# A change to a kernel

A Trainium2 kernel in Tile for eight cores. Each change is traced through the code before it is run; then its result is given, and at the end why.

## The inputs

From the reference program:

~~~python
kernel_name = 'mk_adj_resnorm_d1_adj_256_233329'
_drawn_inputs = setup_float32
def setup_float32(seed: int = 0):
    np.random.seed(seed)
    _w = jnp.asarray
    def _rec_inputs():
        import jax
        import jax.numpy as jnp
        _gk = jax.random.key(0)
        x = -0.0005207 + 1.001 * jax.random.normal(jax.random.fold_in(_gk, 1), (8, 2048, 256), jnp.float32)
        _a = jax.random.bernoulli(jax.random.fold_in(_gk, 2), 0.0078125, (8, 2048, 2048))
        _a = jnp.logical_or(_a, jnp.swapaxes(_a, -1, -2))
        _a = jnp.logical_or(_a, jnp.eye(2048, dtype=bool))
        _af = _a.astype(jnp.float32)
        _af = _af * jax.random.uniform(jax.random.fold_in(_gk, 3), (8, 2048, 2048), jnp.float32, 0.05, 1)
        adj = _af
        return x, adj
    x, adj = _rec_inputs()
    def _L0_gnn_setup():
        import math
        import jax, jax.numpy as jnp
        import numpy as np
        HIDDEN = 256
        HEADS = 8
        HEAD_DIM = HIDDEN // HEADS
        key = jax.random.key(0)
        ks = jax.random.split(key, 8)
        b, n = (2, 4096)
        node_state = jax.random.normal(ks[0], (b, n, HIDDEN), dtype=jnp.float32)
        adjacency = jax.random.uniform(ks[1], (b, n, n), dtype=jnp.float32)
        s = 1.0 / math.sqrt(HIDDEN)
        Wq = jax.random.uniform(ks[2], (HIDDEN, HIDDEN), jnp.float32, -s, s)
        Wk = jax.random.uniform(ks[3], (HIDDEN, HIDDEN), jnp.float32, -s, s)
        Wv = jax.random.uniform(ks[4], (HIDDEN, HIDDEN), jnp.float32, -s, s)
        Wo = jax.random.uniform(ks[5], (HIDDEN, HIDDEN), jnp.float32, -s, s)
        bo = jax.random.uniform(ks[6], (HIDDEN,), jnp.float32, -s, s)
        return {'node_state': node_state, 'adjacency': adjacency, 'Wq': Wq, 'Wk': Wk, 'Wv': Wv, 'Wo': Wo, 'bo': bo}
    _L0_gnn_all = _L0_gnn_setup()
    _L0_gnn_in = {k: v for k, v in _L0_gnn_all.items() if k in ('Wq', 'Wk', 'Wv', 'Wo', 'bo', )}
    del _L0_gnn_all
    return {
        "x": x,
        "adj": adj,
        "L0_gnn_Wq": _L0_gnn_in["Wq"],
        "L0_gnn_Wk": _L0_gnn_in["Wk"],
        "L0_gnn_Wv": _L0_gnn_in["Wv"],
        "L0_gnn_Wo": _L0_gnn_in["Wo"],
        "L0_gnn_bo": _L0_gnn_in["bo"],
    }
def setup_float32(seed=0):
    import zlib
    import numpy as np
    out = dict(_drawn_inputs(seed))
    spreads = {}
    factors = {}
    for name, (base, spread) in spreads.items():
        noise = np.random.default_rng([zlib.crc32(name.encode()), seed]).standard_normal(out[name].shape)
        drawn = base * np.exp(spread * noise) if base else spread * noise
        out[name] = jnp.asarray(drawn.astype(out[name].dtype))
    for name, factor in factors.items():
        out[name] = (out[name] * factor).astype(out[name].dtype)
    return out
def setup_inputs():
    return {k: jnp.asarray(v).astype(jnp.bfloat16) for k, v in setup_float32(0).items()}
~~~

## The kernel

This version passes the check below.

~~~python
from contextlib import ExitStack
import concourse.tile as tile
from concourse import bass, mybir
from concourse.masks import make_identity
F32 = mybir.dt.float32
BF16 = mybir.dt.bfloat16
ACTF = mybir.ActivationFunctionType
ALU = mybir.AluOpType
ENG = mybir.EngineType
N = 2048
D = 256
QB = 512
NCH = N // QB
NKB = 16
REC_LO, REC_HI = 2.0 ** -90, 2.0 ** 40
ADJ_HI = 2.0 ** 60
SCALE = 32.0 ** -0.5
GROUPS = [(0, 3), (3, 3), (6, 2)]
LAG = 4
LAG0 = 6
V_ACT = ()
EARLY = 18
SKIPS = ((5, 20), (9, 24), (13, 28))
NG = 18
BLOCKS = [(0, 0, 4), (1, 0, 4), (2, 0, 4), (3, 0, 2), (3, 2, 1), (3, 3, 1)]
LAST = len(BLOCKS) - 1
def input_shard_spec():
    b = ("core_a", "core_b", "hbm")
    return {"x": (b, None, None), "adj": (b, None, None)}
def kernel(tc: tile.TileContext, ins: dict, outs: list) -> None:
    nc = tc.nc
    x, adj = ins["x"], ins["adj"]
    out = outs[0]
    with ExitStack() as es:
        const = es.enter_context(tc.sbuf_pool(name="const", bufs=1))
        ms = es.enter_context(ExitStack())
        adjp = ms.enter_context(tc.sbuf_pool(name="adjp", bufs=2))
        pp = ms.enter_context(tc.sbuf_pool(name="pp", bufs=10))
        small = ms.enter_context(tc.sbuf_pool(name="small", bufs=2))
        pools = {}
        ident = const.tile([128, 128], BF16, name="ident")
        make_identity(nc, ident[:])
        V1 = const.tile([128, NKB, 8, 33], BF16, name="V1")
        nc.gpsimd.memset(V1[:, :, :, 32:33], 1.0)
        onesrow = const.tile([128, QB], BF16, name="onesrow")
        nc.vector.memset(onesrow[:], 1.0)
        bomat = const.tile([128, D], BF16, name="bomat")
        nc.gpsimd.memset(bomat[:], 0.0)
        eps = const.tile([128, 1], F32, name="eps")
        nc.gpsimd.memset(eps[:], 1e-5)
        eps6 = const.tile([128, 1], F32, name="eps6")
        nc.gpsimd.memset(eps6[:], 1e-6)
        RECS = const.tile([128, 16, 8, 1], F32, name="RECS")
        amax = const.tile([128, NCH, 8], F32, name="amax")
        good = const.tile([128, NG], BF16, name="good")
        flag = const.tile([1, 2], mybir.dt.int32, name="flag")
        xn = const.tile([128, NCH, 4, D], BF16, name="xn")
        wn = {}
        adjn = {}
        def load_x(c, eng=None):
            (eng or nc.sync).dma_start(out=xn[:, c, :, :], in_=x[0, c * QB:(c + 1) * QB, :].rearrange("(p t) c -> p t c", t=4))
        def load_w(nm):
            wn[nm] = const.tile([128, 2, D], BF16, name="wn" + nm)
            nc.sync.dma_start(out=wn[nm][:], in_=ins["L0_gnn_" + nm].rearrange("(a p) c -> p a c", p=128))
        def load_adj(qc, cs=range(4)):
            src = adj[0, qc * QB:(qc + 1) * QB, :].rearrange("(p t) k -> p t k", t=4)
            for c in cs:
                adjn[qc, c] = adjp.tile([128, 4, QB], BF16, name="adjn%d" % c, tag="adjn%d" % c)
                nc.sync.dma_start(out=adjn[qc, c][:], in_=src[:, :, c * QB:(c + 1) * QB])
        load_x(0, nc.scalar)
        load_w("Wq")
        load_w("Wk")
        load_x(1)
        load_w("Wv")
        load_adj(0, [0])
        load_x(2)
        load_adj(0, [1])
        load_x(3)
        load_adj(0, [2, 3])
        load_w("Wo")
        nc.sync.dma_start(out=bomat[0:1, :], in_=ins["L0_gnn_bo"][None, :])
        load_adj(1)
        wT = {}
        xT = const.tile([128, 2, N], BF16, name="xT")
        QT = [const.tile([128, N], BF16, name="QT%d" % g) for g in range(2)]
        KT = [const.tile([128, N], BF16, name="KT%d" % g) for g in range(2)]
        QZ = const.tile([128, 2, N], BF16, name="QZ")
        nc.gpsimd.memset(QZ[:], 0.0)
        adjT = {}
        step = [0, False]
        def copy(eng, dst, src):
            if eng == "act":
                nc.scalar.copy(dst, src)
            else:
                nc.vector.tensor_copy(out=dst, in_=src)
        def mtile(shape, dt):
            if step[1]:
                return pools["acc"].tile(shape, dt, name="acc", tag="acc")
            return pools["misc"].tile(shape, dt, name="m", tag="m")
        def weight_T(nm, eng="dve", ps=None):
            wT[nm] = const.tile([128, 2, D], BF16, name="wT" + nm)
            ps = mtile([128, 2 * QB], BF16) if ps is None else ps
            for a in range(2):
                for c in range(2):
                    nc.tensor.transpose(ps[:, c * D + a * 128: c * D + (a + 1) * 128], wn[nm][:, a, c * 128:(c + 1) * 128], ident[:])
            copy(eng, wT[nm][:].rearrange("p c d -> p (c d)"), ps[:, 0:QB])
        def x_T(c, eng="dve", ps=None):
            ps = mtile([128, 2 * QB], BF16) if ps is None else ps
            for a in range(2):
                for t in range(4):
                    nc.tensor.transpose(ps[:, a * QB + t * 128:a * QB + (t + 1) * 128], xn[:, c, t, a * 128:(a + 1) * 128], ident[:])
            copy(eng, xT[:, :, c * QB:(c + 1) * QB], ps[:].rearrange("p (a q) -> p a q", a=2))
        def proj_T(dst, nm, g, c, eng="dve", ps=None):
            ps = mtile([128, QB], F32) if ps is None else ps
            for a in range(2):
                nc.tensor.matmul(ps[:], wT[nm][:, a, g * 128:(g + 1) * 128], xT[:, a, c * QB:(c + 1) * QB],
                                 start=a == 0, stop=a == 1)
            copy(eng, dst[g][:, c * QB:(c + 1) * QB], ps[:])
            if dst is QT and g == 1:
                for j in range(2):
                    o = 64 + 32 * j
                    nc.sync.dma_start(out=QZ[o:o + 32, j, c * QB:(c + 1) * QB], in_=QT[1][o:o + 32, c * QB:(c + 1) * QB])
        def proj_V(g, c, eng="dve"):
            h0, nh = GROUPS[g]
            M = 32 * nh
            ps = mtile([128, 4, M], F32)
            for t in range(4):
                for a in range(2):
                    nc.tensor.matmul(ps[:, t, :], xT[:, a, c * QB + t * 128: c * QB + (t + 1) * 128],
                                     wT["Wv"][:, a, h0 * 32:h0 * 32 + M], start=a == 0, stop=a == 1)
            a = (V1[:, c * 4:c * 4 + 4, h0:h0 + nh, 0:32], ps[:].rearrange("p t (h d) -> p t h d", h=nh))
            if eng == "act":
                later.setdefault((step[0] + 1, "act"), []).append((0, copy, (eng,) + a))
            else:
                copy(eng, *a)
        def adj_T(qc, kp):
            if kp == 0:
                adjT[qc] = adjp.tile([128, NKB, QB], BF16, name="adjT")
            ps = mtile([128, 2, QB], BF16)
            for i in range(2):
                kb = kp * 2 + i
                c, t = kb // 4, kb % 4
                for qt in range(4):
                    nc.tensor.transpose(ps[:, i, qt * 128:(qt + 1) * 128],
                                        adjn[qc, c][:, qt, t:QB:4], ident[:])
            nc.vector.tensor_scalar(out=adjT[qc][:, kp * 2:kp * 2 + 2, :], in0=ps[:], scalar1=1e-6, scalar2=None,
                                    op0=ALU.add, op1=ALU.max, accum_out=amax[:, qc, kp:kp + 1])
        def warm(n):
            ps = mtile([128, QB], F32)
            for _ in range(n):
                nc.tensor.matmul(ps[:], onesrow[:, 0:128], onesrow[:], start=True, stop=True)
        slots = []
        first = {}
        for b, (c, t0, nt) in enumerate(BLOCKS):
            R = 4 // nt
            for g in range(3):
                first[b, g] = len(slots)
                slots += [(b, g, kb) for kb in range(0, NKB, R)]
        NS = len(slots)
        stile, ptile = {}, {}
        accs = {}
        attn_sb = {}
        def scores(i):
            b, g, kb = slots[i]
            c, t0, nt = BLOCKS[b]
            R, W = 4 // nt, nt * 128
            h0, nh = GROUPS[g]
            q0 = c * QB + t0 * 128
            s = pools["s"].tile([128, nh, R, W], F32, name="s", tag="s")
            for r in range(R):
                if g == 2:
                    for j in range(nh):
                        nc.tensor.matmul(s[:, j, r, :], KT[1][:, (kb + r) * 128:(kb + r + 1) * 128],
                                         QZ[:, j, q0:q0 + W], start=True, stop=True)
                    continue
                for j in range(nh):
                    f, o = (h0 + j) // 4, 32 * ((h0 + j) % 4)
                    nc.tensor.matmul(s[:, j, r, :], KT[f][o:o + 32, (kb + r) * 128:(kb + r + 1) * 128],
                                     QT[f][o:o + 32, q0:q0 + W], start=True, stop=True, tile_position=(o, 0))
            stile[i] = s
        def exp(i):
            b, g, kb = slots[i]
            nt = BLOCKS[b][2]
            nh = GROUPS[g][1]
            st = stile.pop(i)
            if i == NS - 1:
                ptile[i] = [pp.tile([128, nh, 2, nt * 128], BF16, name="p", tag="p") for _ in range(2)]
                for n, p in enumerate(ptile[i]):
                    nc.scalar.activation(p[:], st[:, :, 2 * n:2 * n + 2, :], ACTF.Exp, scale=SCALE)
                return
            p = pp.tile([128, nh, 4 // nt, nt * 128], BF16, name="p", tag="p")
            nc.scalar.activation(p[:].rearrange("p h r w -> p (h r w)"), st[:].rearrange("p h r w -> p (h r w)"),
                                 ACTF.Exp, scale=SCALE)
            ptile[i] = [p]
        def mult(i):
            b, g, kb = slots[i]
            c, t0, nt = BLOCKS[b]
            R, W = 4 // nt, nt * 128
            nh = GROUPS[g][1]
            R //= len(ptile[i])
            for n, p in enumerate(ptile[i]):
                k0 = kb + n * R
                a = adjT[c][:, k0:k0 + R, t0 * 128:t0 * 128 + W].unsqueeze(1).to_broadcast([128, nh, R, W])
                nc.vector.tensor_tensor(out=p[:], in0=p[:], in1=a, op=ALU.mult)
        def pv(i):
            b, g, kb = slots[i]
            nt = BLOCKS[b][2]
            R = 4 // nt
            h0, nh = GROUPS[g]
            hs, nhs, a = group_heads(b, g)
            if kb == 0 and h0 == hs:
                accs[b, a] = pools["misc" if b == LAST and g == 2 else "acc"].tile(
                    [128, nt, nhs, 33], F32, name="acc", tag="m" if b == LAST and g == 2 else "acc")
            acc = accs[b, a]
            ps = ptile.pop(i)
            for r in range(R):
                p, rp = ps[r * len(ps) // R], r % (R // len(ps))
                for j in range(nh):
                    for qt in range(nt):
                        nc.tensor.matmul(acc[:, qt, h0 - hs + j, :], p[:, j, rp, qt * 128:(qt + 1) * 128], V1[:, kb + r, h0 + j, :],
                                         start=(kb + r == 0 and h0 == hs and j == 0 and qt == 0), stop=kb + r == NKB - 1,
                                         skip_group_check=True)
        def group_heads(b, g):
            if b == LAST:
                return GROUPS[2] + (2,) if g == 2 else (0, 6, 0)
            return (0, 8, 0) if BLOCKS[b][2] == 1 else GROUPS[g] + (g,)
        def group_rec(b, g):
            c, t0, nt = BLOCKS[b]
            h0, nh, a = group_heads(b, g)
            nc.vector.reciprocal(RECS[:, c * 4 + t0:c * 4 + t0 + nt, h0:h0 + nh, :], accs[b, a][:, :, :, 32:33])
        def group_out(b, g):
            c, t0, nt = BLOCKS[b]
            h0, nh, a = group_heads(b, g)
            acc = accs.pop((b, a))
            if h0 == 0:
                attn_sb[b] = small.tile([128, nt, 8, 32], BF16, name="attn", tag="attn")
            rec = RECS[:, c * 4 + t0:c * 4 + t0 + nt, h0:h0 + nh, :]
            nc.vector.tensor_tensor(out=attn_sb[b][:, :, h0:h0 + nh, :], in0=acc[:, :, :, 0:32],
                                    in1=rec.to_broadcast([128, nt, nh, 32]), op=ALU.mult)
        def check_adj():
            ok = small.tile([128, NCH * 8], F32, name="oka", tag="oka")
            nc.vector.tensor_scalar(out=ok[:], in0=amax[:].rearrange("p c k -> p (c k)"), scalar1=ADJ_HI, scalar2=None, op0=ALU.is_le)
            nc.vector.tensor_reduce(out=good[:, 17:18], in_=ok[:], axis=mybir.AxisListType.X, op=ALU.min)
        def check_recs(t0, t1):
            n = (t1 - t0) * 8
            r = RECS[:, t0:t1, :, :].rearrange("p t h o -> p (t h o)")
            ok = small.tile([128, n], F32, name="ok", tag="ok")
            nc.vector.tensor_scalar(out=ok[:], in0=r, scalar1=REC_HI, scalar2=None, op0=ALU.is_le)
            both = good[:, 0:16] if n == 16 else ok[:]
            nc.vector.scalar_tensor_tensor(out=both, in0=r, scalar=REC_LO, in1=ok[:], op0=ALU.is_ge, op1=ALU.mult)
            if n > 16:
                nc.vector.tensor_reduce(out=good[:, 16:17], in_=ok[:], axis=mybir.AxisListType.X, op=ALU.min)
        attnT, ysb, mvs, rstds = {}, {}, {}, {}
        def attn_T(b):
            nt = BLOCKS[b][2]
            ps = mtile([128, 2, nt * 128], BF16)
            for t in range(nt):
                for a in range(2):
                    nc.tensor.transpose(ps[:, a, t * 128:(t + 1) * 128],
                                        attn_sb[b][:, t, a * 4:(a + 1) * 4, :].rearrange("p h d -> p (h d)"), ident[:])
            attnT[b] = small.tile([128, 2, nt * 128], BF16, name="attnT", tag="attnT")
            nc.vector.tensor_copy(out=attnT[b][:], in_=ps[:])
        def y_part(b, ts):
            c, t0, nt = BLOCKS[b]
            if b not in mvs:
                mvs[b] = small.tile([128, nt, 2], F32, name="mv", tag="mv")
                ysb[b] = small.tile([128, nt, D], F32, name="ysb", tag="ysb")
            ps = mtile([128, len(ts), D], F32)
            for n, t in enumerate(ts):
                nc.tensor.matmul(ps[:, n, :], ident[:], xn[:, c, t0 + t, :], start=True, stop=False)
                nc.tensor.matmul(ps[:, n, :], onesrow[:, 0:128], bomat[:], start=False, stop=False)
                for g in range(2):
                    nc.tensor.matmul(ps[:, n, :], attnT[b][:, g, t * 128:(t + 1) * 128], wT["Wo"][:, g, :],
                                     start=False, stop=g == 1)
            nc.vector.tensor_copy(out=ysb[b][:, ts[0]:ts[-1] + 1, :], in_=ps[:])
        sts = {}
        def ln_stats(b, t):
            sts[b, t] = small.tile([128, 6], F32, name="st", tag="st")
            nc.vector.bn_stats(out=sts[b, t][:], in_=ysb[b][:, t, :])
        def ln_aggr(b, t):
            nc.vector.bn_aggr(out=mvs[b][:, t, :], in_=sts.pop((b, t))[:])
        def ln_rstd(b):
            nt = BLOCKS[b][2]
            lnv = small.tile([128, nt], F32, name="lnv", tag="lnv")
            rstds[b] = small.tile([128, nt], F32, name="rstd", tag="rstd")
            nc.scalar.activation(lnv[:], mvs[b][:, :, 1], ACTF.Ln, bias=eps[:])
            nc.scalar.activation(rstds[b][:], lnv[:], ACTF.Exp, scale=-0.5)
        ress = {}
        def ln_apply(b, t):
            c, t0, nt = BLOCKS[b]
            if b not in ress:
                ress[b] = small.tile([128, nt * D + NG * (b == len(BLOCKS) - 1)], BF16, name="res", tag="res")
            res = ress[b]
            if b < len(BLOCKS) - 1:
                nc.vector.tensor_scalar(out=res[:, t * D:(t + 1) * D], in0=ysb[b][:, t, :], scalar1=mvs[b][:, t, 0:1],
                                        scalar2=rstds[b][:, t:t + 1], op0=ALU.subtract, op1=ALU.mult)
            else:
                yc = pp.tile([128, D], F32, name="yc", tag="p")
                nc.vector.tensor_scalar(out=yc[:], in0=ysb[b][:, t, :], scalar1=mvs[b][:, t, 0:1], scalar2=None, op0=ALU.subtract)
                nc.vector.tensor_scalar(out=res[:, 0:D], in0=yc[:], scalar1=rstds[b][:, t:t + 1], scalar2=None, op0=ALU.mult)
            if t < nt - 1:
                return
            last = b == len(BLOCKS) - 1
            W = nt * D + NG * last
            ev = adjp.tile([128, 8, W], BF16, name="every", tag="every")
            parts = [slice(0, 64), slice(64, 128)] if last else [slice(0, 128)]
            with tc.collective(replica_groups=[list(range(8))], shared_outs=[ev[:]], sems=len(parts)) as cc:
                for ps, recv in zip(parts, cc.sems):
                    cc.remote_dma_broadcast_einops(ev[ps], res[ps], remote_sem=recv, repeat="R p f -> S p R f")
                for ps, recv in zip(parts, cc.sems):
                    cc.wait_inc(recv, 16, acquire=[ev[ps]])
            for h, ps in enumerate(parts):
                dst = out[:, c * QB:(c + 1) * QB, :].rearrange("r (p t) c -> p r t c", t=4)[ps]
                eng = nc.scalar if h else nc.sync
                if nt == 1:
                    eng.dma_start(out=dst[:, :, t0, :], in_=ev[ps, :, 0:D])
                else:
                    for r in range(8):
                        eng.dma_start(out=dst[:, r, t0:t0 + nt, :], in_=ev[:, r, :].rearrange("p (t c) -> p t c", t=nt))
            if last:
                nc.vector.tensor_reduce(out=flag[0:1, 0:1], in_=ev[0:1, :, D:D + NG], axis=mybir.AxisListType.XY, op=ALU.min)
        tasks = []
        later = {}
        def task(due, ready, cost, fn, *a):
            tasks.append([due, ready, len(tasks), cost, fn, a])
        for c in range(1, 4):
            if c > 1:
                task(4 * c - 4, 0, 650, x_T, c)
                task(4 * c - 3, 0, 650, proj_T, KT, "Wk", 0, c)
        def vtask(due, cost, g, c, on_act):
            task(due, 0, 0 if on_act else cost, proj_V, g, c, "act" if on_act else "dve")
        for c in range(4):
            vtask(4 * c + LAG0 - 1, 600, 0, c, c in V_ACT)
        for kp in range(1, 8):
            task(2 * kp + sum(u <= 2 * kp + n for n, (u, v) in enumerate(SKIPS)), 0, 650, adj_T, 0, kp)
        f = first[0, 1]
        task(f - 5, 0, 650, proj_T, QT, "Wq", 1, 0)
        for c in range(4):
            task(f + 4 * c - (5 if c == 0 else 4), 0, 650, proj_T, KT, "Wk", 1, c)
            vtask(f + 4 * c + LAG - 2, 600, 1, c, False)
            vtask(first[0, 2] + 4 * c + LAG - 2, 450, 2, c, False)
        task(first[1, 0], 20, 480, weight_T, "Wo")
        for b in range(1, 4):
            c = BLOCKS[b][0]
            f = first[b, 0]
            for kp in range(8):
                R = 4 // BLOCKS[b][2]
                task(f + 2 * kp // R - 1, first[b - 1, 0] + LAG + 2, 610, adj_T, c, kp)
            for g in range(2):
                task(first[b, g] - 4, first[b - 1, 0] + LAG + 2, 610, proj_T, QT, "Wq", g, c)
        eng3 = {ENG.PE, ENG.Activation, ENG.DVE}
        with tc.manual_schedule(engines=eng3):
            nc.scalar.preload_act_table_set("natural_log_exp_and_others")
            with tc.psum_pool(name="pro", bufs=1) as pro:
                bank = {}
                for n in ("Wq", "xa", "xb", "Wk", "Qa", "Qb", "K", "K2"):
                    dt = F32 if n[0] in "QK" else BF16
                    bank[n] = pro.tile([128, QB if dt == F32 else 2 * QB], dt, name="pro_" + n)
                def fill(n):
                    for _ in range(n):
                        nc.tensor.matmul(bank["K2"][:], onesrow[:, 0:128], onesrow[:], start=True, stop=True)
                def proj_cols(dst, nm, n, c0, c1, eng):
                    ps = bank[n]
                    for a in range(2):
                        nc.tensor.matmul(ps[:, 0:c1 - c0], wT[nm][:, a, 0:128], xT[:, a, c0:c1], start=a == 0, stop=a == 1)
                    copy(eng, dst[0][:, c0:c1], ps[:, 0:c1 - c0])
                fill(4)
                weight_T("Wq", "act", bank["Wq"])
                for a in range(2):
                    for t in range(4):
                        nc.tensor.transpose(bank["x" + "ab"[a]][:, t * 128:(t + 1) * 128], xn[:, 0, t, a * 128:(a + 1) * 128], ident[:])
                    copy("dve", xT[:, a, 0:QB], bank["x" + "ab"[a]][:, 0:QB])
                weight_T("Wk", "act", bank["Wk"])
                proj_cols(QT, "Wq", "Qa", 0, 256, "dve")
                proj_cols(QT, "Wq", "Qb", 256, 512, "act")
                proj_cols(KT, "Wk", "K", 0, 128, "act")
                proj_cols(KT, "Wk", "K2", 128, 512, "dve")
                x_T(1, "dve", bank["Wk"])
            pools["s"] = ms.enter_context(tc.tile_pool(name="sps", bufs=2, space=bass.MemoryType.PSUM, reuse_waits="tile"))
            pools["acc"] = ms.enter_context(tc.tile_pool(name="acc", bufs=1, space=bass.MemoryType.PSUM, reuse_waits="tile"))
            pools["misc"] = ms.enter_context(tc.tile_pool(name="misc", bufs=1, space=bass.MemoryType.PSUM, reuse_waits="tile"))
            scores(0)
            adj_T(0, 0)
            step[1] = True
            weight_T("Wv")
            step[1] = False
            scores(1)
            proj_T(KT, "Wk", 0, 1)
            aT = None
            def tail_T(a):
                ps = pools["s"].tile([128, 128], BF16, name="s", tag="s")
                nc.tensor.transpose(ps[:], attn_sb[LAST][:, 0, a * 4:(a + 1) * 4, :].rearrange("p h d -> p (h d)"), ident[:])
                return ps
            npv = nm = 0
            lag = [{0: (LAG0,LAG0,LAG), 5: (LAG, 3, 2)}.get(b, (LAG,) * 3)[g] for b, g, kb in slots]
            credit = 0
            short = [any(g == 2 for b, g, kb in slots[i + 1:i + (3 if slots[i][1] == 1 else 2)]) for i in range(NS)] + [False] * (LAG + 2)
            avail = [0]
            for v in short:
                avail.append(avail[-1] + (not v))
            def work(i):
                nonlocal credit
                did = 0
                while True:
                    ready = sorted(t for t in tasks if t[1] <= i)
                    if not ready:
                        break
                    press = any(avail[max(t[0], i)] - avail[i] < m + 1 for m, t in enumerate(ready))
                    if not press and short[i]:
                        break
                    if did and ready[0][0] > i:
                        break
                    if not did and not press and credit < ready[0][3] and i >= EARLY or did == 2:
                        break
                    step[1] = did == 1 and i <= LAG0 - 2
                    t = ready[0]
                    tasks.remove(t)
                    t[4](*t[5])
                    credit -= t[3]
                    did += 1
                    step[1] = False
                    if t[4] in (attn_T, y_part):
                        b = t[5][0]
                        nt = BLOCKS[b][2]
                        h = 0
                        if t[4] is y_part:
                            ts = t[5][1]
                            h = ts[-1] + 1
                            for u in ts:
                                later.setdefault((i + 1 + u - ts[0], "pre"), []).append((335, ln_stats, (b, u)))
                                later.setdefault((i + 1 + u - ts[0], "dve"), []).append((75, ln_aggr, (b, u)))
                        if h < nt:
                            task(i + (12 if b < 2 else 1), i + (2 if b < 2 else 1), 300, y_part, b, list(range(nt))[h:h + 1])
                        else:
                            q = i + (4 if b < 4 else 3)
                            later.setdefault((q, "act"), []).append((0, ln_rstd, (b,)))
                            for u in range(nt):
                                later.setdefault((q + (b < 4) + u, "dve"), []).append((340, ln_apply, (b, u)))
                return did
            later[first[4, 0], "dve"] = [(200, check_adj, ())]
            later[first[LAST, 0] - 3, "dve"] = [(400, check_recs, (0, 14))]
            for i in range(NS + LAG + 2):
                step[0] = i
                if i < NS:
                    exp(i)
                    credit = min(max(credit, -800) + (462 if GROUPS[slots[i][1]][1] == 3 else 150), 1000)
                for cost, fn, a in later.pop((i, "act"), []):
                    fn(*a)
                if i + 2 < NS:
                    scores(i + 2)
                for cost, fn, a in later.pop((i, "pre"), []):
                    fn(*a)
                    credit -= cost
                if i < EARLY:
                    did = work(i)
                    if i < LAG0 and did < 2:
                        step[1] = True
                        warm(1)
                        step[1] = False
                n = i + 1 - len([v for v in SKIPS if v[0] <= i < v[1]])
                while nm < min(n, NS):
                    mult(nm)
                    nm += 1
                for cost, fn, a in later.pop((i, "dve"), []):
                    fn(*a)
                    credit -= cost
                if i >= EARLY:
                    did = work(i)
                n = 0
                while npv < NS and n < 2 + (npv >= first[4, 0]):
                    k = npv
                    b, g, kb = slots[k]
                    nt = BLOCKS[b][2]
                    if i < k + lag[k] or nm <= k or kb == 0 and not (nt == 1 and g) and (accs or n == 0 and k > 0 and i == k + lag[k] and i < NS):
                        break
                    pv(k)
                    npv += 1
                    n += 1
                    c, t0, nt = BLOCKS[b]
                    if kb == NKB - 4 // nt and sum(group_heads(b, g)[:2]) == sum(GROUPS[g]):
                        e = i + 1
                        later.setdefault((e, "dve" if b == LAST else "pre"), []).append((40 * nt, group_rec, (b, g)))
                        later.setdefault((e, "dve"), []).append((125 * nt, group_out, (b, g)))
                        if g == 2 and b < len(BLOCKS) - 1:
                            task(e + (12 if b < 2 else 1), e + (2 if b < 2 else 1), 150 * nt, attn_T, b)
                        break
                if i == NS + 1:
                    aT = [pp.tile([128, 128], BF16, name="aT", tag="p") for a in range(2)]
                    ps0 = tail_T(0)
                    y = pools["acc"].tile([128, 1, D], F32, name="acc", tag="acc")
                    nc.tensor.matmul(y[:, 0, :], ident[:], xn[:, BLOCKS[LAST][0], BLOCKS[LAST][1], :], start=True, stop=False)
                    nc.tensor.matmul(y[:, 0, :], onesrow[:, 0:128], bomat[:], start=False, stop=False)
                for qc, f in ((2, first[1, 0] - 2), (3, first[2, 0] - 2)):
                    if i == f:
                        load_adj(qc)
                if not did and i < NS and not short[i] and i < NS - 2:
                    warm(2)
            assert not tasks and not later, (tasks, later)
            b = len(BLOCKS) - 1
            ps1 = tail_T(1)
            nc.vector.tensor_copy(out=aT[0][:], in_=ps0[:])
            nc.tensor.matmul(y[:, 0, :], aT[0][:], wT["Wo"][:, 0, :], start=False, stop=False)
            nc.vector.tensor_copy(out=aT[1][:], in_=ps1[:])
            check_recs(14, 16)
            nc.tensor.matmul(y[:, 0, :], aT[1][:], wT["Wo"][:, 1, :], start=False, stop=True)
            ysb[b] = y
            mvs[b] = small.tile([128, 1, 2], F32, name="mv", tag="mv")
            cnt = pools["misc"].tile([128, NG], F32, name="m", tag="m")
            nc.tensor.matmul(cnt[:], onesrow[:, 0:128], good[:], start=True, stop=True)
            ln_stats(b, 0)
            ress[b] = small.tile([128, D + NG], BF16, name="res", tag="res")
            nc.vector.tensor_copy(out=ress[b][:, D:D + NG], in_=cnt[:])
            ln_aggr(b, 0)
            ln_rstd(b)
            ln_apply(b, 0)
        safe = nc.values_load(flag[0:1, 0:1], min_val=0, max_val=128)
        ms.close()
        with tc.If(safe < 128):
            true_max(tc, nc, const, adj, out, dict(QT=QT, KT=KT, V1=V1, wTo=wT["Wo"], xn=xn, ident=ident,
                                                   onesrow=onesrow, bomat=bomat, eps=eps, eps6=eps6))
def true_max(tc, nc, const, adj, out, T):
    QT, KT, V1, xn, ident = T["QT"], T["KT"], T["V1"], T["xn"], T["ident"]
    with ExitStack() as es:
        big = es.enter_context(tc.sbuf_pool(name="tm_big", bufs=1))
        sb = es.enter_context(tc.sbuf_pool(name="tm_sb", bufs=2))
        ps_s = es.enter_context(tc.psum_pool(name="tm_s", bufs=1))
        ps_t = es.enter_context(tc.psum_pool(name="tm_t", bufs=2))
        ps_a = es.enter_context(tc.psum_pool(name="tm_a", bufs=1))
        fin = big.tile([128, NCH, 4 * D], BF16, name="fin")
        fin_t = fin[:].rearrange("p c (t d) -> p (c t) d", t=4)
        xn_t = xn[:].rearrange("p c t d -> p (c t) d")
        adj_c = adj[0].rearrange("(c p t) k -> c t p k", c=NCH, t=4)
        dram = es.enter_context(tc.tile_pool(name="tm_dram", bufs=1, space=bass.MemoryType.DRAM))
        qd = dram.tile([D, N], BF16, name="qd")
        kd = dram.tile([D, N], BF16, name="kd")
        for f in range(2):
            nc.sync.dma_start(out=qd[f * 128:(f + 1) * 128, :], in_=QT[f][:])
            nc.sync.dma_start(out=kd[f * 128:(f + 1) * 128, :], in_=KT[f][:])
        with tc.For_i(0, NKB) as i:
            adj_i = adj_c[bass.ds(i // 4, 1), bass.ds(i % 4, 1), :, :].rearrange("c t p k -> p (c t k)")
            an = sb.tile([128, N], BF16, name="an")
            nc.sync.dma_start(out=an[:], in_=adj_i)
            la = sb.tile([128, N], F32, name="la")
            nc.scalar.activation(la[:].rearrange("p (c t q) -> p c t q", c=4, t=4),
                                 an[:].rearrange("p (c q t) -> p c t q", c=4, t=4), ACTF.Ln, bias=T["eps6"][:])
            at = sb.tile([128, 8, 32], BF16, name="at")
            with tc.For_i(0, 8) as h:
                qh = sb.tile([32, 128], BF16, name="qh")
                kh = sb.tile([32, N], BF16, name="kh")
                vh = sb.tile([128, NKB, 33], BF16, name="vh")
                nc.sync.dma_start(out=qh[:], in_=qd[bass.ds(h * 32, 32), bass.ds(i * 128, 128)])
                nc.sync.dma_start(out=kh[:], in_=kd[bass.ds(h * 32, 32), :])
                nc.vector.tensor_copy(out=vh[:], in_=V1[:, :, bass.ds(h, 1), :].rearrange("p k o d -> p k (o d)"))
                s = ps_s.tile([128, N], F32, name="s")
                for n in range(4):
                    nc.tensor.matmul(s[:, n * QB:(n + 1) * QB], qh[:], kh[:, n * QB:(n + 1) * QB],
                                     start=True, stop=True, tile_position=(0, 0))
                z = sb.tile([128, N], F32, name="z")
                nc.vector.scalar_tensor_tensor(out=z[:], in0=s[:], scalar=SCALE, in1=la[:], op0=ALU.mult, op1=ALU.add)
                mx = sb.tile([128, 2], F32, name="mx")
                nc.vector.tensor_reduce(out=mx[:, 0:1], in_=z[:], axis=mybir.AxisListType.X, op=ALU.max)
                nc.vector.tensor_scalar(out=mx[:, 1:2], in0=mx[:, 0:1], scalar1=-1.0, scalar2=None, op0=ALU.mult)
                p = sb.tile([128, N], BF16, name="p")
                nc.scalar.activation(p[:], z[:], ACTF.Exp, bias=mx[:, 1:2])
                pT = sb.tile([128, NKB, 128], BF16, name="pT")
                for half in range(2):
                    tp = ps_t.tile([128, 8, 128], BF16, name="tp")
                    for k in range(8):
                        kb = half * 8 + k
                        nc.tensor.transpose(tp[:, k, :], p[:, kb * 128:(kb + 1) * 128], ident[:])
                    nc.vector.tensor_copy(out=pT[:, half * 8:half * 8 + 8, :], in_=tp[:])
                acc = ps_a.tile([128, 33], F32, name="acc")
                for kb in range(NKB):
                    nc.tensor.matmul(acc[:], pT[:, kb, :], vh[:, kb, :], start=kb == 0, stop=kb == NKB - 1)
                rec = sb.tile([128, 1], F32, name="rec")
                nc.vector.reciprocal(rec[:], acc[:, 32:33])
                nc.vector.tensor_scalar(out=at[:, bass.ds(h, 1), :].rearrange("p o d -> p (o d)"), in0=acc[:, 0:32], scalar1=rec[:], scalar2=None, op0=ALU.mult)
            tp = ps_t.tile([128, 2, 128], BF16, name="tp")
            aT = sb.tile([128, 2, 128], BF16, name="aT")
            for a in range(2):
                nc.tensor.transpose(tp[:, a, :], at[:, a * 4:(a + 1) * 4, :].rearrange("p h d -> p (h d)"), ident[:])
            nc.vector.tensor_copy(out=aT[:], in_=tp[:])
            xr = sb.tile([128, D], BF16, name="xr")
            nc.vector.tensor_copy(out=xr[:], in_=xn_t[:, bass.ds(i, 1), :].rearrange("p o c -> p (o c)"))
            y = ps_a.tile([128, D], F32, name="y")
            for g in range(2):
                nc.tensor.matmul(y[:], aT[:, g, :], T["wTo"][:, g, :], start=g == 0, stop=False)
            nc.tensor.matmul(y[:], ident[:], xr[:], start=False, stop=False)
            nc.tensor.matmul(y[:], T["onesrow"][:, 0:128], T["bomat"][:], start=False, stop=True)
            st = sb.tile([128, 6], F32, name="st")
            mv = sb.tile([128, 2], F32, name="mv")
            nc.vector.bn_stats(out=st[:], in_=y[:])
            nc.vector.bn_aggr(out=mv[:], in_=st[:])
            rs = sb.tile([128, 2], F32, name="rs")
            nc.scalar.activation(rs[:, 0:1], mv[:, 1:2], ACTF.Ln, bias=T["eps"][:])
            nc.scalar.activation(rs[:, 1:2], rs[:, 0:1], ACTF.Exp, scale=-0.5)
            nc.vector.tensor_scalar(out=fin_t[:, bass.ds(i, 1), :].rearrange("p o c -> p (o c)"), in0=y[:],
                                    scalar1=mv[:, 0:1], scalar2=rs[:, 1:2], op0=ALU.subtract, op1=ALU.mult)
        for c in range(NCH):
            ev = big.tile([128, 8, 4 * D], BF16, name="tm_ev%d" % c)
            with tc.collective(replica_groups=[list(range(8))], shared_outs=[ev[:]], sems=1) as cc:
                (recv,) = cc.sems
                cc.remote_dma_broadcast_einops(ev[:], fin[:, c, :], remote_sem=recv, repeat="R p f -> S p R f")
                cc.wait_inc(recv, 16, acquire=[ev[:]])
            for r in range(8):
                nc.sync.dma_start(out=out[r, c * QB:(c + 1) * QB, :].rearrange("(p t) c -> p t c", t=4),
                                  in_=ev[:, r, :].rearrange("p (t c) -> p t c", t=4))
~~~

## The check

Each version is built for the chip and then run in the instruction-level simulator with its race detector on. The run must end, and the outputs must be finite and agree with the reference within bounds. A version can fail by a data race, a semaphore race, a deadlock, NaN or inf, wrong values, a read of memory that it has not written, or a refusal by the build. The simulator fills memory that was never written with NaN and refuses most reads of bytes that still belong to an earlier tile. Tile gives a tile its slot at its first write; tiles of one tag take their slots in the order in which the code first writes them, while other ready work may be reordered; a deadlock over slots is found when the kernel is built. The race detector takes semaphore waits and drains, with what follows from them, as order. Queue order serves between TensorE's matmuls and transposes, except in the row-tile case below; on another engine it does not order a compute instruction's write after an earlier compute instruction's read, whatever the distance. It also counts as data races, when nothing orders them, two engines on one PSUM bank and 32-partition quadrant, reads included; two matmuls from different row tiles of one tiling mode into one bank and quadrant; and two Pool instructions in which different Q7 cores both read or both write the same 16 partitions, the cores being counted from each operand's start partition. A wait on an engine's compute instruction covers its earlier compute instructions. Most reads of SBUF or PSUM bytes last written under another tensor's name are refused, padding included.

## Change 1, to the kernel above

~~~diff
--- before.py
+++ after.py
@@ -17,10 +17,10 @@
 SCALE = 32.0 ** -0.5
 GROUPS = [(0, 3), (3, 3), (6, 2)]
 LAG = 4
-LAG0 = 6
-V_ACT = ()
-EARLY = 18
-SKIPS = ((5, 20), (9, 24), (13, 28))
+LAG0 = 4
+V_ACT = (1, 2)
+EARLY = 6
+SKIPS = ()
 NG = 18
 BLOCKS = [(0, 0, 4), (1, 0, 4), (2, 0, 4), (3, 0, 2), (3, 2, 1), (3, 3, 1)]
 LAST = len(BLOCKS) - 1
@@ -334,9 +334,9 @@
         for kp in range(1, 8):
             task(2 * kp + sum(u <= 2 * kp + n for n, (u, v) in enumerate(SKIPS)), 0, 650, adj_T, 0, kp)
         f = first[0, 1]
-        task(f - 5, 0, 650, proj_T, QT, "Wq", 1, 0)
+        task(f - 4, 0, 650, proj_T, QT, "Wq", 1, 0)
         for c in range(4):
-            task(f + 4 * c - (5 if c == 0 else 4), 0, 650, proj_T, KT, "Wk", 1, c)
+            task(f + 4 * c - (4 if c == 0 else 4), 0, 650, proj_T, KT, "Wk", 1, c)
             vtask(f + 4 * c + LAG - 2, 600, 1, c, False)
             vtask(first[0, 2] + 4 * c + LAG - 2, 450, 2, c, False)
         task(first[1, 0], 20, 480, weight_T, "Wo")
~~~

### Trace

1. Hunks, in order.
 - Constants: `LAG0` 6→4 changes `lag` for block 0 groups 0 and 1, the `vtask` dues `4 * c + LAG0 - 1`, the early `warm(1)` range and `step[1]` (tag "acc" or "m").
 - `V_ACT = (1, 2)` sends two V1 copies to ScalarE through `later`, at task cost 0.
 - `EARLY = 6` moves `work(i)` from before `mult` to after it for steps 6..17, and turns on the credit test there.
 - `SKIPS = ()` sets the adj_T dues to `2 * kp` and makes `n = i + 1`, so mult(i) is emitted at step i.
 - Second hunk: QT g1 and KT g1 c0 become due at 12 instead of 11. The buffers are QT[1], QZ and KT[1].

2. V_ACT. `later.setdefault((step[0] + 1, "act"), [])` is filled during work at step i and popped at step i+1, after `exp(i+1)`. Could the single "m" slot lock up? The next misc writer on PE waits for that copy. The copy waits only for the proj_V matmuls and for exp(i+1), whose `scores(i + 1)` PE received at step i-1. No cycle forms. The source is PSUM and the destination SBUF, both legal for ScalarE.

3. LAG0 and the acc bank. `warm(1)` with `step[1]` uses the "acc" tag for steps 0..3. The first `pv(0)` comes at i = 4, since `i < k + lag[k]` blocks earlier ones, and it allocates the acc tile after those. V0 must precede pv(0). Its due is 3, and step 5 below places it at step 1. Closed.

4. The work rules, needed for the order. A first task is taken freely while i < 6, and afterwards under press or credit. A second is taken only if due, because of `if did and ready[0][0] > i: break`. Block 0 has R = 1, so slot i in 0..15 is (0, 0, i), and `short` is False there. Tasks due by 8, sorted by (due, ready, index): adj1 2, V0 3, x_T(2) 4, adj2 4, KT c2 5, adj3 6, V1 7, x_T(3) 8, adj4 8. That makes nine. x_T(3) has index 2 and adj4 index 11, so x_T(3) goes first.

5. First trips.
 - i=0 adj1; the next task is due at 3 > 0, so the loop breaks.
 - i=1 V0; i=2 x_T(2); i=3 adj2; i=4 KT c2; i=5 adj3. Each time the next due exceeds i, so exactly one task runs.
 - mult(2) at i=2 finds adj1, and mult(4) at i=4 finds adj2 from step 3.
 - scores(8) at i=6 finds KT c2 from step 4.

6. From i=6 the order is mult, then work. mult(6) reads adjT blocks 6 and adj3 ran at step 5, so it is covered. In work(6), does a task run? For adj4 at m=2, `avail[8] - avail[6]` = 2 < 3, so press holds: V1 runs, then x_T(3) is due at 8 > 6 and the loop breaks. In work(7), adj4 at m=1 has 1 < 2, press again: x_T(3) runs, then adj4 is due at 8 > 7 and the loop breaks. Eight steps have taken eight tasks, and adj4 is the ninth.

7. Middle trip, i=8. `n = 9`, `nm = 8`, so `mult(8)` is emitted. It has `k0 = 8` and reads `adjT[c][:, k0:k0 + R, ...]`, block 8. The only writer of blocks 8 and 9 is adj_T(0, 4), through `adjT[qc][:, kp * 2:kp * 2 + 2, :]`. It is still in `tasks`; `if i >= EARLY: did = work(i)` emits it later in the same step. DVE is in `eng3` under `manual_schedule`, so the code order is the queue order. A later write cannot become a dependency of an earlier read.

8. Could another write cover block 8? adjT[0] is allocated by kp 0 as the first tile of its tag in `adjp`, and only blocks 0..7 are filled by then. No memset touches it. The bytes are unwritten, so the read meets the NaN fill, and p would carry it into pv(8).

9. Later places. Step 8 does adj4, step 9 KT c3 (adj5 is due at 10 > 9). At i=10 mult(10) needs adj5, again emitted only after it. scores(12) at i=10 finds KT c3 from step 9. The second hunk's QT and KT g1 chunk 0 first matter to scores(16) at i=14; they are due at 12. That part does not change the finding.

10. Forecast: the emission order is fixed by Python, so mult(8) reads an unwritten part of adjT[0] on every schedule. That read comes before any NaN reaches an output, which makes G the first failure expected; E is the neighbouring label, if only the NaN is reported. No race or deadlock ranked above it was found.

Verdict before the run: it reads memory that it has not written, or goes out of bounds (chance of passing: 4 in 100).

### Result

The version read memory that it had not written, or went out of bounds.

~~~text
concourse.bass_interp.WorkerFailure: Worker process crashed during simulation: 1 (exit code 1), 2 (exit code 1), 3 (exit code 1), 4 (exit code 1), 5 (exit code 1), 6 (exit code 1), 7 (exit code 1), 8 (exit code 1)
Worker 1 raised RuntimeError: Attempt to read data for sbuf tensor adjT_237 (id: 37) accessed memory that's uninitialized
(The other workers' errors are in this exception's `raised`, and on stderr.)
~~~

## Trying a fix

Step 7 found this fault: `adjT_237` is the adjT[0] tile whose block 8 `mult(8)` reads before adj_T(0, 4) is emitted. From `EARLY` on, each adj_T must be emitted one step sooner; moving its due keeps `EARLY`, `SKIPS` and `LAG0` as changed.

~~~diff
--- before.py
+++ after.py
@@ -333,5 +333,5 @@
             vtask(4 * c + LAG0 - 1, 600, 0, c, c in V_ACT)
         for kp in range(1, 8):
-            task(2 * kp + sum(u <= 2 * kp + n for n, (u, v) in enumerate(SKIPS)), 0, 650, adj_T, 0, kp)
+            task(2 * kp - 1 + sum(u <= 2 * kp + n for n, (u, v) in enumerate(SKIPS)), 0, 650, adj_T, 0, kp)
         f = first[0, 1]
         task(f - 4, 0, 650, proj_T, QT, "Wq", 1, 0)
~~~

With dues of `2 * kp - 1`, adj1 to adj7 run at steps 0, 2, 5, 7, 9, 11 and 13, before mult 2, 4, 6 and so on. The shifted order still places KT c2 at step 4, KT c3 at 9, V1 at 6, V2 at 10 and QT and KT g1 at 12. Each ScalarE copy of V1 comes before the next "m" tile. The remaining risk is a later crowded step, which looks small because later blocks already use this one-step lead. Chance of passing: 91 in 100.

The patched version passed the check.

The run confirms the move of the adj_T dues; the patched version was not run on a chip. The patch cures the fault and keeps every value that the change set. It gives up one step of room in the dues. It also moves adj_T 2 ahead of x_T(2), which the fault did not require. Shifting the dues from `kp` 4 up is another place to mend.

## Why change 1 failed

The deciding rule is the code's emission order under `manual_schedule`: a block's writer has to be emitted before the mult that reads it. In the kernel before the change, `EARLY = 18` put `work` first in these steps, and `SKIPS` delayed the mults.

The fault would be real on a chip too (not run): the Trainium skill's PSUM page calls VectorE's queue strict FIFO, so the multiply would use leftover SBUF bytes.

The trace in hindsight. The forecast was right. Step 7 decided it, resting on the recount in steps 4 to 6, which holds. The result settles what step 10 left between a NaN and a refusal: the simulator refused the read, so the NaN of step 8 never reached `p`. The second instance in step 9, `mult(10)` ahead of adj_T 5, was never reached in the run. The patched version lacks it, because adj_T 5 is then due at 9 and runs in step 9 together with KT c3. No step rested on left-out lines.

To carry over. When a change to a hand-ordered schedule moves producer tasks after their consumer within a step, check that every producer is emitted in a step before the one that first reads its output. A due date alone does not show this, since the picker may take a task ahead of its due date, so run the task picker by hand past the switch-over step.
